# A change to a kernel

A Trainium2 kernel in Tile. Each change is traced through the code before it is run; then its result is given, and at the end why.

## The inputs

From the reference program:

~~~python
kernel_name = 'mk_gnn_preln_d2_gnn_128_32db7b'
~~~

The reference program's inputs, by name, type and shape:

~~~text
x: float32 [30000, 128]
src: int32 [960000]
dst: int32 [960000]
edge_type_32: int32 [960000]
edge_type_4: int32 [960000]
edge_weight1: float32 [960000, 1]
L0_gnn_basis1: float32 [8, 128, 128]
L0_gnn_coeff1: float32 [32, 8]
L0_gnn_bias1: float32 [128]
L0_gnn_basis2: float32 [8, 128, 128]
L0_gnn_coeff2: float32 [32, 8]
L0_gnn_bias2: float32 [128]
L1_gnn_Wk: float32 [4, 128, 128]
L1_gnn_bk: float32 [4, 128]
L1_gnn_Wq: float32 [4, 128, 128]
L1_gnn_bq: float32 [4, 128]
L1_gnn_Wv: float32 [4, 128, 128]
L1_gnn_bv: float32 [4, 128]
L1_gnn_Ws: float32 [4, 128, 128]
L1_gnn_b: float32 [4, 128]
~~~

## The kernel

This version passes the check below. Parts that the changes do not touch are left out, as marked.

~~~python
from contextlib import ExitStack
import concourse.bass as bass
import concourse.tile as tile
from concourse import mybir
from concourse._compat import with_exitstack
from concourse.bass import ds
from concourse.masks import make_identity
F32 = mybir.dt.float32
I32 = mybir.dt.int32
BF16 = mybir.dt.bfloat16
AF = mybir.ActivationFunctionType
ALU = mybir.AluOpType
# ... lines 13 to 16 left out
P = 128
D = 128
# ... lines 19 to 25 left out
B = 8
T = 4
TP = 128
NT = E // TP
G = 3
GE = G * TP
W = 32
NGR = NT // G
S = 5
SB = 5
NQ = 20
NS = NQ * SB
BEGINS = [NQ // 4 * q for q in range(1, 4)]
NGS = S * SB
NTS = NGS * G
NG = S * NS
TQ = -(-S * G // 4)
NI = NGR // NG
VB = 120
NPI = N // NI
PERIOD = NG * VB // NPI
LAG = 3 * VB
NX = N + LAG
# ... lines 49 to 54 stand in the diff
def rows_of(col, n):
    size = 1
# ... lines 57 to 62 stand in the diff
def kernel_body(
    ctx: ExitStack,
    tc: tile.TileContext,
    x: bass.AP,
    src: bass.AP,
    dst: bass.AP,
    et4: bass.AP,
    norm: bass.AP,
    first: bass.AP,
    first_st: bass.AP,
    dst_row: bass.AP,
    et32_row: bass.AP,
    et4_row: bass.AP,
    basis1: bass.AP,
    coeff1: bass.AP,
    bias1: bass.AP,
    basis2: bass.AP,
    coeff2: bass.AP,
    bias2: bass.AP,
    wk: bass.AP,
    bk: bass.AP,
    wq: bass.AP,
# ... lines 85 to 90 left out
):
    nc = tc.nc
    PSUM = bass.MemoryType.PSUM
    h0 = nc.dram_tensor("h0", (N, D), F32, kind="Internal").ap()
    h1 = nc.dram_tensor("h1", (NX, D), F32, kind="Internal").ap()
    agg1 = nc.dram_tensor("agg1", (NA, D), F32, kind="Internal").ap()
    agg2 = nc.dram_tensor("agg2", (NA, D), F32, kind="Internal").ap()
    ktab = nc.dram_tensor("ktab", (NX * T, D), F32, kind="Internal").ap()
    qvtab = nc.dram_tensor("qvtab", (NX * T, 2 * D), F32, kind="Internal").ap()
# ... lines 100 to 102 left out
    ce2 = nc.dram_tensor("ce2", (NI * NS, TP, S * G * B), F32, kind="Internal").ap()
# ... lines 104 to 111 left out
    consts = ctx.enter_context(tc.tile_pool(name="consts", bufs=1))
    ident = consts.tile([P, P], F32, name="ident")
    make_identity(nc, ident)
    icol = consts.tile([P, 1], F32, name="icol")
    nc.gpsimd.iota(icol, pattern=[[0, 1]], base=0, channel_multiplier=1,
                   allow_small_or_imprecise_dtypes=True)
    icol4 = consts.tile([P, 1], F32, name="icol4")
    for q in range(4):
        nc.gpsimd.iota(icol4[q * R:(q + 1) * R], pattern=[[0, 1]], base=0, channel_multiplier=1,
                       allow_small_or_imprecise_dtypes=True)
    irow = consts.tile([P, W], F32, name="irow")
    nc.gpsimd.iota(irow, pattern=[[1, W]], base=0, channel_multiplier=0,
# ... lines 124 to 128 left out
    basis = basis1, basis2
    coeff = consts.tile([P, 4, 2, B], F32, name="coeff")
# ... lines 131 to 134 left out
    def normalised(pool, xt, kn, name, p=P):
# ... lines 136 to 143 left out
        hn = pool.tile([p, kn, D], F32, name=f"{name}_hn")
        for k in range(kn):
            nc.vector.tensor_scalar(hn[:, k, :], xt[:, k, :], mv[:, k, 0:1], rs[:, k:k + 1],
                                    op0=ALU.subtract, op1=ALU.mult)
        return hn
    def step(table, i):
        return table[ds(i * (P * KN), P * KN), :].rearrange("(p k) d -> p k d", k=KN)
    state = ctx.enter_context(tc.tile_pool(name="state", bufs=1))
# ... lines 152 to 160 left out
    with tc.tile_pool(name="prep", bufs=2) as prep, tc.tile_pool(name="pre", bufs=4) as pre, \
            tc.tile_pool(name="prep_ps", bufs=1, space=PSUM) as prep_ps:
        lo = prep.tile([TP, CH], F32, name="lo", bufs=1)
        hi = prep.tile([TP, CH], F32, name="hi", bufs=1)
        def edge_chunk(c):
# ... lines 166 to 169 left out
            def load():
# ... lines 171 to 184 left out
            return load, less, lowest, highest
# ... lines 186 to 189 left out
        def load(i):
# ... lines 191 to 222 left out
        with tc.manual_schedule():
            between = edge_steps()
            for i in range(4):
                load(i)
# ... lines 227 to 229 left out
            for i in range(STEPS):
                load(i + 4)
# ... lines 232 to 239 left out
        nc.vector.tensor_scalar(bad[:, 1, :], hi, float(W - 1), None, op0=ALU.is_gt)
        nbad = prep.tile([TP, 1], F32, name="nbad", bufs=1)
        nc.vector.tensor_reduce(nbad, bad, AX.XY, ALU.add)
        at = prep.tile([NI, NG], I32, name="at", bufs=1)
        nc.sync.dma_start(at, first.rearrange("(i g) -> i g", i=NI))
        even = prep.tile([NI, NG], F32, name="even", bufs=1)
        nc.gpsimd.iota(even, pattern=[[-NPI // NG, NG]], base=N + LAG - LEAD - W,
                       channel_multiplier=-NPI, allow_small_or_imprecise_dtypes=True)
        nc.vector.tensor_tensor(even, at, even, ALU.is_gt)
# ... lines 249 to 255 left out
    def node_weights(nodew):
        wall = nodew.tile([P, 3, T, D], F32, name="wall")
        ball = nodew.tile([P, 3, T, D], F32, name="ball")
# ... lines 259 to 262 left out
        for w in (wall, ball):
            nc.vector.tensor_scalar(w[:, 2], w[:, 2], 1.0 / T, None, op0=ALU.mult)
        four = nodew.tile([P, T, D], F32, name="four")
        nc.sync.dma_start(four, ws.rearrange("t d f -> d t f"))
        wsm = nodew.tile([P, D], F32, name="wsm")
        nc.vector.tensor_reduce(wsm, four.rearrange("p t f -> p f t"), AX.X, ALU.add)
        nc.vector.tensor_scalar(wsm, wsm, 1.0 / T, None, op0=ALU.mult)
        return wall, ball, wsm
    def node_tables(pool, ps, wall, ball, hn, krows, qvrows):
        pt = ps.tile([P, P], F32, name="pt")
        nc.tensor.transpose(pt, hn, ident)
        hT = pool.tile([P, P], F32, name="hT")
        nc.scalar.activation(hT, pt, AF.Relu)
        kt = pool.tile([P, T, D], F32, name="kt")
        qvt = pool.tile([P, T, 2, D], F32, name="qvt")
        to = (kt, qvt[:, :, 0, :], qvt[:, :, 1, :])
        for a in range(3):
            pw = ps.tile([P, T, D], F32, name="pw", bufs=4)
            nc.tensor.matmul(pw.rearrange("p t f -> p (t f)"), lhsT=hT,
                             rhs=wall[:, a].rearrange("p t f -> p (t f)"), start=True, stop=True)
            if a == 1:
                nc.scalar.copy(to[a], pw)
            else:
                nc.vector.tensor_add(to[a], pw, ball[:, a])
        nc.scalar.dma_start(krows, kt.rearrange("p t f -> p (t f)"))
        nc.sync.dma_start(qvrows, qvt.rearrange("p t a f -> p (t a f)"))
        return hT
    knode = ktab.rearrange("(n t) f -> n (t f)", t=T)
    qvnode = qvtab.rearrange("(n t) f -> n (t f)", t=T)
    def sorted_path():
        for u in range(NPI // VB):
            late = min(g for g in range(NG)
# ... lines 295 to 315 stand in the diff
                                for n, step_ in extra(i, npool) if extra else ():
# ... lines 317 to 324 stand in the diff
                                        step()
                                run(i, io, pool, ps, cp, iw, ic, beside)
# ... lines 327 to 335 stand in the diff
                    tc.previous_stage_wait(engine)
            def stage_tile(io, name, array, dt, i, k, more=0):
                t = io.tile([TP, NTS + more], dt, name=name)
                nc.sync.dma_start(t, array[:, ds(i * (NQ * NTS) + k * NTS, NTS + more)])
                return t
            def firsts(io, i, k):
                t = io.tile([1, 32], I32, name="firsts")
                nc.sync.dma_start(t, first_st[ds(i * NQ + k, 1), :])
                return t
            def bases(t, engine):
                _, vals = nc.values_load_multi_w_load_instructions(
                    t[:, :NGS], engines=[engine],
                    min_val=0, max_val=N - 1, skip_runtime_bounds_check_because=IN_RANGE)
                return vals
            def edge_row(row, i, s, n):
                return bass.AP(tensor=row.tensor, offset=(i * NG + s * S) * GE,
                               ap=[[0, n], [GE, S], [1, GE]])
            def add_windows(po, base, s):
                for g in range(S):
                    to = agg[:, ds(base[s % SB * S + g], W)]
                    nc.vector.tensor_add(to, to, po[:, g, :])
            def rel_body(table, weights, second):
# ... lines 358 to 369 stand in the diff
                    stage = {}
                    er, oh, pc, ce, ce_next, ab, po, base = {}, {}, {}, {}, {}, {}, {}, {}
                    def loads(k):
                        stage[k] = [stage_tile(io, "idx", src, I32, i, k),
                                    stage_tile(io, "relc", reld, F32, i, k),
                                    firsts(io, i, k)]
                        if not second:
                            stage[k].append(
                                stage_tile(io, "nrm", norm, F32, i, k, 4 * TQ - S * G))
                    def types(s):
                        er[s] = pool.tile([P, TQ, TP], I32, name="er")
                        nc.sync.dma_start(
                            er[s].rearrange("p c e -> p (c e)"),
                            bass.AP(tensor=et32_row.tensor, offset=(i * NG + s * S) * GE,
                                    ap=[[TQ * TP, 4], [0, R], [1, TQ * TP]]))
                    def onehot(s):
                        oh[s] = pool.tile([P, TQ, TP], F32, name="oh")
                        nc.vector.tensor_scalar(oh[s], er[s], icol4, None, op0=ALU.is_equal)
                        at = TQ * 8 * B
                        pc[s] = cp[:TP, at:2 * at].rearrange("p (c q l b) -> p c q l b", c=TQ, q=4,
                                                             l=2)
                        for c in range(TQ):
                            nc.tensor.matmul(pc[s][:, c].rearrange("p q l b -> p (q l b)"),
                                             lhsT=oh[s][:, c, :],
                                             rhs=coeff.rearrange("p q l b -> p (q l b)"),
                                             start=True, stop=True)
                    def coefficients(s):
                        t0 = s % SB * S * G
                        nrm = stage[s // SB][-1][:, t0:t0 + 4 * TQ]
                        for to, l in ((ce, 0), (ce_next, 1)):
                            to[s] = pool.tile([TP, 4, TQ, B], F32, name=f"ce{l}")
                            nc.vector.tensor_mul(
                                to[s], pc[s][:, :, :, l].rearrange("p c q b -> p q c b"),
                                nrm.rearrange("p (q c) -> p q c", q=4).unsqueeze(3).to_broadcast(
                                    [TP, 4, TQ, B]))
                            to[s] = to[s].rearrange("p q c b -> p (q c) b")
                    def block_rows(s):
                        return ce2[ds(i * NS + s, 1)].rearrange("o p e -> (o p) e")
# ... lines 408 to 410 left out
                    def kept(s):
                        ce[s] = pool.tile([TP, S * G, B], F32, name="ce", bufs=4)
                        nc.sync.dma_start(ce[s].rearrange("p t b -> p (t b)"), block_rows(s))
                    def bases_out(s):
                        po[s] = pos[s % 2]
                        for b in range(B):
                            nc.tensor.matmul(po[s].rearrange("p s w -> p (s w)"),
                                             lhsT=bas[:, b, :],
                                             rhs=ab[s][:, b].rearrange("p s w -> p (s w)"),
                                             start=(b == 0), stop=(b == B - 1))
                    loads(0)
                    if second:
                        kept(0)
                        kept(1)
                    else:
                        types(0)
                        onehot(0)
                        coefficients(0)
                        types(1)
                        onehot(1)
                    for s in range(NS):
                        k = s // SB
                        if s % SB == 0:
                            if k in BEGINS:
                                tc.stage_boundary()
                            if k + 1 < NQ:
                                loads(k + 1)
                        if s % SB == 2 and k in (0, *BEGINS):
                            leave_stage()
                        idx, relc, start = stage[k][:3]
                        if s + 2 < NS:
                            (kept if second else types)(s + 2)
                        ab[s] = pool.tile([P, B, S, W], F32, name="ab")
                        t0 = s % SB * S * G
                        nc.vector.tensor_tensor(
                            hits, iw[:TP].unsqueeze(1).to_broadcast([TP, S * G, W]),
                            relc[:, t0:t0 + S * G].unsqueeze(2).to_broadcast([TP, S * G, W]),
# ... lines 448 to 478 stand in the diff
                    bases_out(NS - 1)
                    for s in (NS - 2, NS - 1):
                        add_windows(po[s], base[NQ - 1], s)
                return start
            def gate_body(i, io, pool, ps, cp, iw, ic, beside):
                stage = {}
                kb, oh, kw, sel, pk, qv, po, base, kbase = {}, {}, {}, {}, {}, {}, {}, {}, {}
                def loads(k):
                    stage[k] = [firsts(io, i, k)] + [stage_tile(io, *a, i, k) for a in (
                        ("qi", qidx, I32), ("relc", reld, F32))]
                def types(s):
                    kb[s] = pool.tile([P, S, GE], BF16, name="kb")
                    nc.sync.dma_start(kb[s], edge_row(kcode, i, s, P))
                def window(n):
                    k = n // NGS
                    if n % NGS == 0:
                        kbase[k] = bases(stage[k][0], SP)
                    kw[n] = pool.tile([P, D], F32, name="kw", bufs=10)
                    nc.sync.dma_start(kw[n], ktab[ds(kbase[k][n % NGS] * T, P), :])
                def onehot(s):
                    oh[s] = pool.tile([P, S, GE], F32, name="oh")
# ... lines 500 to 513 stand in the diff
                                         rhs=kw[n], start=True, stop=True)
                def sums(n):
# ... lines 516 to 522 stand in the diff
                                         rhs=sel[s][:, g * G + j, :],
# ... lines 524 to 533 stand in the diff
                        if k in BEGINS:
                            tc.stage_boundary()
                        if k + 1 < NQ:
                            loads(k + 1)
                    if g == 0 and s % SB == 2 and k in (0, *BEGINS):
# ... lines 539 to 569 stand in the diff
                    cols, rows = agg[:, ds(at, VB)], ds(at, VB)
                    got = {}
                    def load():
                        nc.sync.dma_start(xt, x[rows, :])
                    def relu():
                        nc.scalar.activation(r, cols, AF.Relu, bias=b1c)
                    def turn():
                        got["pr"] = ps.tile([P, 4 * D], F32, name="bank")[:VB, :D]
                        got["px"] = ps.tile([P, 4 * D], F32, name="bank")[:, :VB]
                        nc.tensor.transpose(got["pr"], r, ident)
                        nc.tensor.transpose(got["px"], xt, ident[:VB, :VB])
                    def copy():
                        nc.scalar.copy(h, got["pr"])
# ... lines 583 to 589 stand in the diff
                b4 = weights.tile([P, T], F32, name="b4")
                nc.scalar.dma_start(b4, bass.AP(tensor=bs.tensor, offset=bs.offset,
                                                ap=[[1, P], [D, T]]))
# ... lines 593 to 616 stand in the diff
                        nc.scalar.activation(rs, mv[:, 1:2], AF.Sqrt, bias=eps[:VB])
                    def norm_():
                        nc.vector.reciprocal(rs, rs)
# ... lines 620 to 631 stand in the diff
                    def biased(a, to):
                        def go():
                            pw = got[a].rearrange("p (t f) -> p t f", t=T)
                            if a == 1:
                                nc.scalar.copy(to, pw)
                            else:
                                nc.vector.tensor_add(to, pw, ball[:VB, a])
                        return go
                    def store(table, t):
                        def go():
                            nc.scalar.dma_start(
# ... lines 643 to 662 stand in the diff
                    def copy():
                        nc.scalar.copy(c, agg[:, ds(at, VB)])
                    def turn():
                        got["pr"] = ps.tile([VB, D], F32, name="pr")
                        nc.tensor.transpose(got["pr"], c, ident)
                    def back():
# ... lines 669 to 675 stand in the diff
                dr, er, kr = (pool.tile([size, GE], t, name=n) for n, t in (
                    ("dr", I32), ("er_row", I32), ("kr", F32)))
                kc = pool.tile([size, GE], BF16, name="kc")
                width = NQ * NTS // 4
                sx, ex = (pool.tile([TP, width], I32, name=n) for n in ("sx", "ex"))
                def part(h):
                    cols = ds(i * (NQ * NTS) + h * width, width)
                    def rows(array):
                        return bass.AP(tensor=array.tensor, offset=(i * NG + h * size) * GE,
                                       ap=[[GE, size], [1, GE]])
                    def load():
                        nc.sync.dma_start(dr, rows(dst_row))
                        nc.sync.dma_start(er, rows(et4_row))
                        nc.sync.dma_start(sx, src[:, cols])
                        nc.sync.dma_start(ex, et4[:, cols])
                    def less():
                        nc.vector.tensor_tensor(kr, dr, dr[:, 0:1].to_broadcast([size, GE]),
                                                ALU.subtract)
                        nc.vector.scalar_tensor_tensor(sx, sx, float(T), ex, op0=ALU.mult,
                                                       op1=ALU.add)
                    def typed():
                        nc.vector.scalar_tensor_tensor(kc, kr, float(T), er, op0=ALU.mult,
                                                       op1=ALU.add)
                    def store():
                        nc.scalar.dma_start(rows(kcode), kc)
                        nc.scalar.dma_start(qidx[:, cols], sx)
                    at = NGS + 1 + h * 10
# ... lines 703 to 710 stand in the diff
            diff = cs.tile([TP, TP], F32, name="diff")
            nc.gpsimd.iota(diff, pattern=[[1, TP]], base=0, channel_multiplier=-1,
                           allow_small_or_imprecise_dtypes=True)
            earlier = cs.tile([TP, TP], F32, name="earlier")
            nc.vector.tensor_scalar(earlier, diff, 0.0, None, op0=ALU.is_lt)
            spare = cs.tile([P, 1], F32, name="spare")
            nc.vector.tensor_scalar(spare, icol, float(NP), None, op0=ALU.add)
            b1 = cs.tile([P, D], F32, name="b1")
            nc.scalar.dma_start(b1, rows_of(bias1, P))
            b2 = cs.tile([P, D], F32, name="b2")
            nc.scalar.dma_start(b2, rows_of(bias2, P))
            with tc.tile_pool(name="sfill", bufs=3) as pre:
                for q in range(NA // P):
                    nc.scalar.dma_start(agg1[q * P:(q + 1) * P, :], b1)
                nc.scalar.dma_start(agg2[NP:, :], b2)
                nc.scalar.dma_start(out[NP:NA, :], b2)
                with tc.For_i(0, NP // (P * KN), 1) as i:
                    xt = pre.tile([P, KN, D], F32, name="xt")
                    nc.sync.dma_start(xt, step(x, i))
                    a = pre.tile([P, KN, D], F32, name="a")
                    nc.vector.tensor_add(a, xt, b2.unsqueeze(1).to_broadcast([P, KN, D]))
                    nc.sync.dma_start(step(agg2, i), a)
            def edges(pool, i, names):
                got = []
                for name, col, dt in names:
                    t = pool.tile([TP, G], dt, name=name)
                    nc.sync.dma_start(t, col[:, ds(i * G, G)])
                    got.append(t)
                return got
            def targets(pool, ps, di):
                dcol = pool.tile([TP, G], F32, name="dcol")
                nc.vector.tensor_copy(dcol, di)
                same = pool.tile([TP, G, TP], F32, name="same")
                seen = pool.tile([TP, G], F32, name="seen")
                scr = pool.tile([TP, TP], F32, name="scr")
                for j in range(G):
                    drow = ps.tile([TP, TP], F32, name="drow")
                    nc.tensor.transpose(drow, dcol[:, j:j + 1].to_broadcast([TP, TP]),
                                        ident[:TP, :TP])
# ... lines 750 to 762 left out
            def rel_conv(table, to, weights, cof, relu):
                bas = cs.tile([P, B, D], F32, name="bas", bufs=2)
                nc.scalar.dma_start(bas, weights.rearrange("b d f -> d b f"))
                with tc.tile_pool(name="slow", bufs=2) as pool, \
                        tc.tile_pool(name="slow_ps", bufs=1, space=PSUM) as ps, \
# ... lines 768 to 770 left out
                    hg = pool.tile([TP, G, D], F32, name="hg")
                    for j in range(G):
                        gather(hg[:, j, :], table, idx[:, j:j + 1])
                    if relu:
                        hr = pool.tile([TP, G, D], F32, name="hr")
                        nc.scalar.activation(hr, hg, AF.Relu)
                        hg = hr
# ... lines 778 to 783 left out
                    pc = ps.tile([TP, G, B], F32, name="pc")
# ... lines 785 to 787 left out
                    ce = pool.tile([TP, G, B], F32, name="ce")
                    nc.vector.tensor_mul(ce, pc, wc.unsqueeze(2).to_broadcast([TP, G, B]))
                    same, row = targets(pool, ps, di)
                    for j in range(G):
                        sb = pool.tile([TP, B, TP], F32, name="sb")
                        nc.vector.tensor_mul(
                            sb, same[:, j, :].unsqueeze(1).to_broadcast([TP, B, TP]),
                            ce[:, j, :].unsqueeze(2).to_broadcast([TP, B, TP]))
                        ab = pool.tile([P, B, TP], F32, name="ab")
                        for q in range(2):
                            half = slice(q * B // 2, (q + 1) * B // 2)
                            pa = ps.tile([P, B // 2, TP], F32, name="pa", bufs=2)
                            nc.tensor.matmul(pa.rearrange("p b w -> p (b w)"), lhsT=hg[:, j, :],
                                             rhs=sb[:, half, :].rearrange("p b w -> p (b w)"),
                                             start=True, stop=True)
                            nc.scalar.copy(ab[:, half, :], pa)
                        po = ps.tile([TP, D], F32, name="po")
                        for b in range(B):
                            nc.tensor.matmul(po, lhsT=ab[:, b, :], rhs=bas[:, b, :],
                                             start=(b == 0), stop=(b == B - 1))
                        o = pool.tile([TP, D], F32, name="o")
                        nc.scalar.copy(o, po)
                        scatter_add(to, row[:, j:j + 1], o)
            rel_conv(h0, agg1, basis[0], coeff[:R, 0, 0], False)
            rel_conv(agg1, agg2, basis[1], coeff[:R, 0, 1], True)
            with tc.tile_pool(name="snodew", bufs=1) as nodew, \
                    tc.tile_pool(name="snode", bufs=2) as node, \
                    tc.tile_pool(name="snode_ps", bufs=1, space=PSUM) as nps:
                wall, ball, wsm = node_weights(nodew)
                b4 = nodew.tile([P, T, D], F32, name="b4")
# ... lines 818 to 820 left out
                nc.vector.tensor_scalar(bsm, bsm, 1.0 / T, None, op0=ALU.mult)
                with tc.For_i(0, NB, 1) as i:
                    xt = node.tile([P, 1, D], F32, name="xt")
                    nc.sync.dma_start(xt[:, 0, :], agg2[ds(i * P, P), :])
                    hn = normalised(node, xt, 1, "snode")
                    hT = node_tables(node, nps, wall, ball, hn[:, 0, :], knode[ds(i * P, P), :],
                                     qvnode[ds(i * P, P), :])
                    po = nps.tile([P, D], F32, name="po")
                    nc.tensor.matmul(po, lhsT=hT, rhs=wsm, start=True, stop=True)
                    ot = node.tile([P, D], F32, name="ot")
                    nc.vector.tensor_add(ot, xt[:, 0, :], bsm)
                    nc.vector.tensor_add(ot, ot, po)
                    nc.scalar.dma_start(out[ds(i * P, P), :], ot)
            with tc.tile_pool(name="gslow", bufs=2) as pool, \
                    tc.tile_pool(name="gslow_ps", bufs=2, space=PSUM) as ps, \
# ... lines 836 to 839 left out
                nc.vector.scalar_tensor_tensor(qi, idx, float(T), e4, op0=ALU.mult, op1=ALU.add)
                ki = pool.tile([TP, G], I32, name="ki")
                nc.vector.scalar_tensor_tensor(ki, di, float(T), e4, op0=ALU.mult, op1=ALU.add)
                k = pool.tile([TP, G, D], F32, name="k")
                qv = pool.tile([TP, G, 2 * D], F32, name="qv")
                for j in range(G):
                    gather(qv[:, j, :], qvtab[:NP * T, :], qi[:, j:j + 1])
                    gather(k[:, j, :], ktab[:NP * T, :], ki[:, j:j + 1])
                s = pool.tile([TP, G, D], F32, name="s")
                nc.vector.tensor_add(s, k, qv[:, :, :D])
                eta = pool.tile([TP, G, D], F32, name="eta")
                nc.scalar.activation(eta, s, AF.Sigmoid)
                msg = pool.tile([TP, G, D], F32, name="msg")
                nc.vector.tensor_mul(msg, eta, qv[:, :, D:])
                same, row = targets(pool, ps, di)
                for j in range(G):
                    po = ps.tile([TP, D], F32, name="po")
                    nc.tensor.matmul(po, lhsT=same[:, j, :], rhs=msg[:, j, :], start=True,
                                     stop=True)
                    o = pool.tile([TP, D], F32, name="o")
                    nc.scalar.copy(o, po)
# ... lines 861 to 865 left out
def kernel(**inputs):
# ... lines 867 to 872 left out
    def by_tile(v):
        return np.ascontiguousarray(v.reshape(NT, TP).T)
# ... lines 875 to 877 left out
    first_st = np.zeros((NI * NQ, 32), np.int32)
    first_st[:, :NGS] = first.reshape(NI * NQ, NGS)
# ... lines 880 to 909 left out
    for name, v in arrays.items():
        v = np.ascontiguousarray(v)
        fed[f"in_{name}"] = v
        args.append(nc.dram_tensor(f"in_{name}", v.shape, mybir.dt.from_np(v.dtype),
                                   kind="ExternalInput").ap())
    args.append(nc.dram_tensor("out_x", (NX, D), F32, kind="ExternalOutput").ap())
# ... lines 916 to 919 left out
~~~

## The check

Each version is built for the chip and then run in the instruction-level simulator with its race detector on. The run must end, and the outputs must be finite and agree with the reference within bounds. A version can fail by a data race, a semaphore race, a deadlock, NaN or inf, wrong values, a read of memory that it has not written, or a refusal by the build. The simulator fills memory that was never written with NaN and refuses most reads of bytes that still belong to an earlier tile. Tile gives a tile its slot at its first write; tiles of one tag take their slots in the order in which the code first writes them, while other ready work may be reordered; a deadlock over slots is found when the kernel is built.

## Change 1, to the kernel above

~~~diff
--- before.py
+++ after.py
@@ -49,6 +49,8 @@
 LEAD = 2 * VB
 GAP = 8
 EPS = 1e-5
+AHEAD = 2
+WINDOWS = 6
 CH = 5
 PX, KX = 120, 10
 IN_RANGE = "destinations are node numbers, below N"
@@ -57,6 +59,11 @@
     for s in col.shape:
         size *= s
     return bass.AP(tensor=col.tensor, offset=col.offset, ap=[[0, n], [1, size]])
+class Corner:
+    def __init__(self, ap):
+        self.ap = ap
+    def tile(self, shape, dt, name):
+        return self.ap[:shape[0], :shape[1]]
 def column_of(row):
     return bass.AP(tensor=row.tensor, offset=row.offset, ap=[[1, row.shape[0]], [1, 1]])
 @with_exitstack
@@ -295,21 +302,27 @@
                        if min((g // S + 2) * S + S - 2, NG) > u * PERIOD)
             assert (u + 1) * VB - late * NPI // NG <= LEAD
         with ExitStack() as all_:
-            def edge_pass(name, body, after, banks, extra=None):
+            def edge_pass(name, body, after, banks, extra=None, rest=None):
                 with ExitStack() as held:
                     weights = held.enter_context(tc.tile_pool(name=f"{name}_w", bufs=1))
                     steps, start = after(weights), body(weights)
                     with tc.tile_pool(name=f"{name}_io", bufs=4) as io, \
                             tc.tile_pool(name=f"{name}", bufs=2) as pool, \
                             tc.tile_pool(name=f"{name}_n", bufs=1) as npool, \
-                            tc.tile_pool(name=f"{name}_nps", bufs=banks, space=PSUM) as nps, \
                             tc.tile_pool(name=f"{name}_c", bufs=1, space=PSUM) as cps, \
-                            tc.tile_pool(name=f"{name}_ps", bufs=2, space=PSUM) as ps:
+                            tc.tile_pool(name=f"{name}_ps", bufs=2, space=PSUM) as ps, \
+                            ExitStack() as more:
                         cp = cps.tile([P, 4 * D], F32, name="cp")
+                        if banks:
+                            nps = more.enter_context(
+                                tc.tile_pool(name=f"{name}_nps", bufs=banks, space=PSUM))
+                        else:
+                            nps = Corner(cp[:, D:2 * D])
+                        corner = cps.tile([P, 4 * D], F32, name="corner") if rest else None
                         iw, ic = cp[:, :W], cp[:, W:W + 1]
                         nc.vector.tensor_copy(iw, irow)
                         nc.vector.tensor_copy(ic, icol)
-                        run = start(cps)
+                        run = start(cps, cp)
                         with tc.For_i(0, NI, 1, iteration_sync="staggered") as i:
                             with tc.manual_schedule():
                                 todo = {}
@@ -317,8 +330,9 @@
                                     todo.setdefault(n, []).append(step_)
                                 for u in range(NPI // VB):
                                     at = i * -NPI + (N + LAG - (u + 1) * VB)
-                                    for n, step in steps(at, npool, nps, 2):
-                                        todo.setdefault(u * PERIOD + n, []).append(step)
+                                    for n, step in steps(at, npool, nps, 4, corner):
+                                        todo.setdefault(min(u * PERIOD + n, NG - 1),
+                                                        []).append(step)
                                 assert W < TQ * 8 * B and max(todo) < NG
                                 def beside(n):
                                     for step in todo.get(n, ()):
@@ -327,9 +341,10 @@
                     left = LAG // VB
                     with tc.tile_pool(name=f"{name}_l", bufs=left) as lpool, \
                             tc.tile_pool(name=f"{name}_lps", bufs=8, space=PSUM) as lps:
-                        for together in zip(*(steps(at, lpool, lps, left)
-                                              for at in range(0, LAG, VB))):
-                            for _, step in together:
+                        together = list(zip(*(steps(at, lpool, lps, left)
+                                              for at in range(0, LAG, VB))))
+                        for n in rest or range(len(together)):
+                            for _, step in together[n]:
                                 step()
             def leave_stage():
                 for engine in ENGINES:
@@ -358,12 +373,13 @@
                 def start(npool):
                     bas = npool.tile([P, B, D], F32, name="bas")
                     nc.scalar.dma_start(bas, weights.rearrange("b d f -> d b f"))
-                    def fixed(cps):
+                    def fixed(cps, cp):
                         n = S * W
                         pb = cps.tile([P, 4 * D], F32, name="pb")
                         pos = [pb[:, q * n:(q + 1) * n].rearrange("p (s w) -> p s w", s=S)
                                for q in range(2)]
-                        hits = cps.tile([TP, S * G, W], F32, name="hits")
+                        hits = (cp[:TP, W:W + S * G * W].rearrange("p (t w) -> p t w", w=W)
+                                if second else cps.tile([TP, S * G, W], F32, name="hits"))
                         return lambda *args: body(bas, pos, hits, *args)
                     return fixed
                 def body(bas, pos, hits, i, io, pool, ps, cp, iw, ic, beside):
@@ -448,31 +464,36 @@
                             ALU.is_equal)
                         for g in range(S):
                             t0 = (s % SB * S + g) * G
-                            hg = pool.tile([TP, G, D], F32, name="hg", bufs=5)
+                            hg = pool.tile([TP, G, D], F32, name="hg", bufs=7)
                             for j in range(G):
                                 gather(hg[:, j, :], table, idx[:, t0 + j:t0 + j + 1])
-                            pa = ps.tile([P, B, W], F32, name="pa", bufs=3)
-                            sb = pool.tile([TP, G, B, W], F32, name="sb", bufs=4)
+                            if g % 2 == 0:
+                                pa = ps.tile([P, 2, B, W], F32, name="pa", bufs=3)
+                            sb = pool.tile([TP, G, B, W], F32, name="sb", bufs=6)
                             of = slice(g * G, (g + 1) * G)
                             nc.vector.tensor_mul(
                                 sb, hits[:, of, :].unsqueeze(2).to_broadcast([TP, G, B, W]),
                                 ce[s][:, of, :].unsqueeze(3).to_broadcast([TP, G, B, W]))
                             for j in range(G):
-                                nc.tensor.matmul(pa.rearrange("p b w -> p (b w)"),
+                                nc.tensor.matmul(pa[:, g % 2].rearrange("p b w -> p (b w)"),
                                                  lhsT=hg[:, j, :],
                                                  rhs=sb[:, j].rearrange("p b w -> p (b w)"),
                                                  start=(j == 0), stop=(j == G - 1))
-                            nc.scalar.copy(ab[s][:, :, g, :], pa)
-                            if g == 1 and s:
-                                bases_out(s - 1)
-                            if g == 2 and not second and s + 1 < NS:
-                                coefficients(s + 1)
+                            if g % 2 or g == S - 1:
+                                nc.scalar.copy(
+                                    ab[s][:, :, g - g % 2:g + 1, :],
+                                    pa[:, :g % 2 + 1].rearrange("p g b w -> p b g w"))
+                            if g == 2:
+                                if s > 1:
+                                    add_windows(po[s - 2], base[(s - 2) // SB], s - 2)
+                                if s:
+                                    bases_out(s - 1)
+                                if not second and s + 1 < NS:
+                                    coefficients(s + 1)
+                                if not second and s + 2 < NS:
+                                    onehot(s + 2)
                             if g == 3 and not second:
                                 keep(s)
-                                if s + 2 < NS:
-                                    onehot(s + 2)
-                            if g == 3 and s > 1:
-                                add_windows(po[s - 2], base[(s - 2) // SB], s - 2)
                             if g == 3 and s % SB == 1:
                                 base[k] = bases(start, DVE)
                             beside(s * S + g)
@@ -500,14 +521,14 @@
                     nc.vector.tensor_tensor(oh[s], kb[s],
                                             ic.unsqueeze(2).to_broadcast([P, S, GE]),
                                             ALU.is_equal)
-                    sel[s] = pool.tile([TP, S * G, W], F32, name="sel", bufs=3)
+                    sel[s] = pool.tile([TP, S * G, W], F32, name="sel", bufs=4)
                     t0 = s % SB * S * G
                     relc = stage[s // SB][2][:, t0:t0 + S * G]
                     nc.vector.tensor_tensor(
                         sel[s], iw[:TP].unsqueeze(1).to_broadcast([TP, S * G, W]),
                         relc.unsqueeze(2).to_broadcast([TP, S * G, W]), ALU.is_equal)
                 def keys(n):
-                    pk[n] = ps.tile([TP, G, D], F32, name="pk", bufs=4)
+                    pk[n] = ps.tile([TP, G, D], F32, name="pk", bufs=AHEAD + 3)
                     for j in range(G):
                         nc.tensor.matmul(pk[n][:, j, :],
                                          lhsT=oh[n // S][:, n % S, j * TP:(j + 1) * TP],
@@ -516,7 +537,7 @@
                     s, g = n // S, n % S
                     if g == 0:
                         po[s] = ps.tile([P, S, W], F32, name="po")
-                    msg = pool.tile([TP, G, D], F32, name="msg", bufs=3)
+                    msg = pool.tile([TP, G, D], F32, name="msg", bufs=5)
                     nc.vector.tensor_mul(msg, pk[n], qv[n][:, :, 1, :])
                     for j in range(G):
                         nc.tensor.matmul(po[s][:, g, :], lhsT=msg[:, j, :],
@@ -524,10 +545,11 @@
                                          start=(j == 0), stop=(j == G - 1))
                 loads(0)
                 types(0)
-                for n in range(S):
+                for n in range(WINDOWS):
                     window(n)
                 onehot(0)
-                keys(0)
+                for n in range(AHEAD):
+                    keys(n)
                 for n in range(NG):
                     s, g, k = n // S, n % S, n // NGS
                     if n % NGS == 0:
@@ -539,31 +561,32 @@
                         leave_stage()
                     if g == 0 and s + 1 < NS:
                         types(s + 1)
-                    if n + S < NG:
-                        window(n + S)
-                    qv[n] = pool.tile([TP, G, 2, D], F32, name="qv", bufs=10)
+                    if n + WINDOWS < NG:
+                        window(n + WINDOWS)
+                    qv[n] = pool.tile([TP, G, 2, D], F32, name="qv", bufs=9)
                     t0 = n % NGS * G
                     for j in range(G):
                         gather(qv[n][:, j].rearrange("p a f -> p (a f)"), qvtab,
                                stage[k][1][:, t0 + j:t0 + j + 1])
-                    if n + 1 < NG:
-                        keys(n + 1)
+                    if n + AHEAD < NG:
+                        keys(n + AHEAD)
                     nc.vector.tensor_add(pk[n], pk[n], qv[n][:, :, 0, :])
                     nc.scalar.activation(pk[n], pk[n], AF.Sigmoid)
                     if n > 1:
                         sums(n - 2)
                     if g == 1 and s + 1 < NS:
                         onehot(s + 1)
-                    if g == 4 and s:
-                        add_windows(po[s - 1], base[(s - 1) // SB], s - 1)
+                    if g == 1 and s > 1:
+                        add_windows(po[s - 2], base[(s - 2) // SB], s - 2)
                     if g == 4 and s % SB == 0:
                         base[k] = bases(stage[k][0], DVE)
                     beside(n)
                 sums(NG - 2)
                 sums(NG - 1)
-                add_windows(po[NS - 1], base[NQ - 1], NS - 1)
+                for s in (NS - 2, NS - 1):
+                    add_windows(po[s], base[NQ - 1], s)
             def after_first(weights):
-                def steps(at, pool, ps, deep):
+                def steps(at, pool, ps, deep, corner=None):
                     xt = pool.tile([VB, D], F32, name="xt", bufs=deep)
                     r = pool.tile([P, VB], F32, name="r")
                     h = pool.tile([VB, D], F32, name="h")
@@ -583,7 +606,7 @@
                         nc.vector.tensor_scalar(cols, got["px"], b2c, None, op0=ALU.add)
                     def store():
                         nc.scalar.dma_start(h1[rows, :], h)
-                    return (0, load), (1, relu), (3, turn), (4, copy), (5, store)
+                    return (0, load), (1, relu), (3, turn), (9, copy), (9, store)
                 return steps
             def after_second(weights):
                 wall, ball, wsm = node_weights(weights)
@@ -593,24 +616,26 @@
                 bsc = weights.tile([P, 1], F32, name="bsc")
                 nc.vector.tensor_reduce(bsc, b4, AX.X, ALU.add)
                 nc.vector.tensor_scalar(bsc, bsc, 1.0 / T, None, op0=ALU.mult)
-                def steps(at, pool, ps, deep):
+                def steps(at, pool, ps, deep, corner=None):
                     cols, rows = agg[:, ds(at, VB)], ds(at, VB)
                     xs = pool.tile([P, VB], F32, name="xs", bufs=deep)
                     st = pool.tile([VB, 6], F32, name="st")
                     mv = pool.tile([VB, 2], F32, name="mv")
                     rs = pool.tile([VB, 1], F32, name="rs")
                     hn = pool.tile([VB, D], F32, name="hn")
-                    hT = pool.tile([P, VB], F32, name="hT")
+                    hT = pool.tile([P, VB], F32, name="hT", bufs=2)
                     kt = pool.tile([VB, T, D + GAP], F32, name="kt")[:, :, :D]
-                    qvt = pool.tile([VB, T, 2 * D + GAP], F32, name="qvt")[:, :, :2 * D]
+                    qvt = pool.tile([VB, T, 2 * D + GAP], F32, name="qvt", bufs=2)[:, :, :2 * D]
                     got = {}
-                    def bank(name, a, b):
-                        got[name] = ps.tile([P, 4 * D], F32, name="bank")[:a, :b]
+                    def small(name, a, b, place):
+                        got[name] = (ps.tile([P, 4 * D], F32, name="bank")[:a, :b]
+                                     if corner is None else
+                                     corner[:a, place * D:place * D + b])
                         return got[name]
                     def copy():
                         nc.scalar.copy(xs, cols)
                     def rows_():
-                        nc.tensor.transpose(bank("px", VB, D), xs, ident)
+                        nc.tensor.transpose(small("px", VB, D, 0), xs, ident)
                     def stats():
                         nc.vector.bn_stats(st, got["px"])
                         nc.vector.bn_aggr(mv, st)
@@ -620,12 +645,13 @@
                         nc.vector.tensor_scalar(hn, got["px"], mv[:, 0:1], rs, op0=ALU.subtract,
                                                 op1=ALU.mult)
                     def turn():
-                        nc.tensor.transpose(bank("pt", P, VB), hn, ident[:VB, :VB])
+                        nc.tensor.transpose(small("pt", P, VB, 1), hn, ident[:VB, :VB])
                     def relu():
                         nc.scalar.activation(hT, got["pt"], AF.Relu)
                     def weight(a):
                         def go():
-                            nc.tensor.matmul(bank(a, VB, T * D), lhsT=hT,
+                            got[a] = ps.tile([P, 4 * D], F32, name="bank")[:VB, :T * D]
+                            nc.tensor.matmul(got[a], lhsT=hT,
                                              rhs=wall[:, a].rearrange("p t f -> p (t f)"),
                                              start=True, stop=True)
                         return go
@@ -643,20 +669,20 @@
                                 table[rows, :].rearrange("p (t f) -> p t f", t=T), t)
                         return go
                     def part():
-                        nc.tensor.matmul(bank("po", P, VB), lhsT=wsm, rhs=hT, start=True,
+                        nc.tensor.matmul(small("po", P, VB, 2), lhsT=wsm, rhs=hT, start=True,
                                          stop=True)
                     def own():
                         nc.vector.scalar_tensor_tensor(cols, xs, bsc, got["po"], op0=ALU.add,
                                                        op1=ALU.add)
-                    return ((0, copy), (1, rows_), (2, stats), (3, norm_), (4, turn), (5, relu),
-                            (6, weight(0)), (6, weight(1)),
-                            (7, biased(0, kt)), (7, biased(1, qvt[:, :, :D])),
-                            (7, weight(2)), (7, part),
-                            (8, biased(2, qvt[:, :, D:])), (8, own), (8, store(knode, kt)),
-                            (9, store(qvnode, qvt)))
+                    return ((0, copy), (1, rows_), (7, stats), (7, norm_), (7, turn),
+                            (11, relu), (12, weight(0)), (12, part),
+                            (15, weight(1)), (17, biased(0, kt)), (17, own),
+                            (18, weight(2)), (18, store(knode, kt)),
+                            (20, biased(1, qvt[:, :, :D])), (23, biased(2, qvt[:, :, D:])),
+                            (24, store(qvnode, qvt)))
                 return steps
             def after_third(weights):
-                def steps(at, pool, ps, deep):
+                def steps(at, pool, ps, deep, corner=None):
                     c = pool.tile([P, VB], F32, name="c")
                     o = pool.tile([VB, D], F32, name="o")
                     got = {}
@@ -669,7 +695,7 @@
                         nc.scalar.copy(o, got["pr"])
                     def store():
                         nc.scalar.dma_start(out[ds(at, VB), :], o)
-                    return (1, copy), (3, turn), (4, back), (5, store)
+                    return (1, copy), (3, turn), (8, back), (9, store)
                 return steps
             def codes(i, pool):
                 size = NG // 4
@@ -703,8 +729,9 @@
                     return (at, load), (at + 5, less), (at + 6, typed), (at + 7, store)
                 return [step_ for h in range(4) for step_ in part(h)]
             edge_pass("c1", rel_body(h0, basis[0], False), after_first, 2, codes)
-            edge_pass("c2", rel_body(h1, basis[1], True), after_second, 2)
-            edge_pass("g", lambda weights: lambda cps: gate_body, after_third, 1)
+            edge_pass("c2", rel_body(h1, basis[1], True), after_second, 2,
+                      rest=(0, 1, 2, 3, 4, 5, 6, 9, 12, 8, 13, 11, 14, 15, 7, 10))
+            edge_pass("g", lambda weights: lambda cps, cp: gate_body, after_third, 0)
     def any_path():
         with ExitStack() as all_:
             cs = all_.enter_context(tc.tile_pool(name="slowc", bufs=1))
~~~

### Trace

1. Hunks in order.
- `AHEAD = 2`, `WINDOWS = 6`; class `Corner` returns slices of a fixed AP.
- `edge_pass`: `nps` is a pool or `Corner(cp[:, D:2 * D])`; `corner` is one PSUM bank when `rest` is set; `start(cps, cp)`.
- Loop: `deep` 2→4, positions clamped to `NG - 1`. Tail: order from `rest`.
- `fixed`: c2 `hits` moves into `cp`.
- `rel_body`: `hg` 7, `sb` 6, `pa` holds two groups; `add_windows`, `bases_out`, `coefficients`, `onehot` all at g == 2.
- `gate_body`: `sel` 4, `pk` 5, `msg` 5, `qv` 9; windows 6 ahead, keys 2 ahead; `add_windows` for s − 2 at g == 1.
- `after_first`, `after_second`, `after_third`: new positions; `small` uses `corner`; `hT`, `qvt` bufs 2; g pass `banks` 0.

2. Constants. NS = 100, NGS = 25, NG = 500, TQ = 4. E and N are left out. PERIOD = 60000 // NPI with NPI / VB blocks; the old last position 9 satisfied the assert. The removed `(g // S + 2) * S + S - 2` timing in the `late` assert was g == 3 for window s − 2; the new rel add is at g == 2, gate at g == 1 of s (group 5s' + 11 for window s', under 5s' + 13). Both adds stay inside the asserted bound.

3. PSUM banks (8, 2 KiB each). `pa` = 2·8·32·4 = 2048 B, one bank.
- c1: cp 1, pb 1, hits (15·32·4 = 1920 B) 1, nps 2, pa 3 = 8.
- c2: cp 1, corner 1, pb 1, nps 2, pa 3 = 8. `hits` occupies `cp` columns 32..512, exactly the bank end. It overwrites `ic` (column 32); `rel_body` reads `iw` only in the printed lines and uses `icol4` for its own one-hot, and `pc` (columns 256..512) is not made when `second`. No live data lost.
- g: cp 1, pk 5 (1536 B each, padded), po 2 (640 B) = 8, nps 0.
All fit.

4. `pa` pairing. g = 0 writes half 0 with `start=(j == 0)`, g = 1 writes half 1 with its own start. Does the second start damage half 0? The Trainium skill, "PSUM — Partial Sum Buffer", states that a first matmul clears written-bits over the bank but not data. Half 0's group has stopped, and only `nc.scalar.copy` reads it afterwards. g = 1 copies `ab[:, :, 0:2]` from `pa[:, :2]`; g = 3 copies 2:4; g = 4 copies 4:5 from `pa[:, :1]`, half 0 only, so the unwritten half is never read. Shapes [P, B, 2, W] match after `p g b w -> p b g w`.

5. `pos` bank `pb`. At g == 2 of s: `add_windows(po[s - 2])` reads `pos[s % 2]`, then `bases_out(s - 1)` writes `pos[(s - 1) % 2]`. `pos[s % 2]` is next written by `bases_out(s)` at s + 1, after its read. End: s = 99 adds 97, writes 98; the tail writes 99 and adds 98, 99. `base[0]` is set at s = 1, g = 3; first use s = 2, g = 2. `base[1]` at s = 6, first use for window 5 at s = 7. `coefficients(s + 1)` reads `pc` before `onehot(s + 2)` overwrites it, as written. `er[s + 2]` is loaded at the top of s.

6. `after_second` in the loop. `bank` tag, 2 slots: weight0 (12, read 17), weight1 (15, read 20), weight2 (18, needs weight0's slot, freed at 17, read 23). No cycle. `corner`: px columns 0..128, pt 128..248, po 256..376; each is one start-and-stop matmul, read at 7, 11, 17. Is a corner region overwritten by the next block before its read? px of u + 1 at PERIOD + 1 against 7, po at PERIOD + 12 against 17: safe for PERIOD > 6. `rs` Sqrt sits in `stats`, before `norm_`, both at 7 in tuple order. `kt` (1 slot) written 17, stored 18. `qvt` written 20, stored 24, two slots. `own` writes `cols` at 17 instead of 8; those columns belong to the block being retired, ahead of no window by the LEAD margin, whose proof concerns `copy` at 0. Do the next iteration's windows reach a late `own`? All steps clamp to 499 within the same iteration, in block order.

7. `after_first`: `turn` at 3 takes both `bank` slots, `copy` frees them at 9; the next `turn` at PERIOD + 3 must come later in program order, needing PERIOD ≥ 6 with tie order by u favouring the earlier block. The old schedule of c2 spanned 0..9 with single-slot tiles such as `hT` (5..7), which does not fix PERIOD. The added bufs = 2 on `hT` (11..18) and `qvt` (20..24) leave two blocks' overlap tolerated.

8. Tail of c2, LAG // VB = 3 blocks, 8 `bank` slots, `corner` None. `rest` is a permutation of 0..15. New tuple indices: 0 copy, 1 rows_, 2 stats, 3 norm_, 4 turn, 5 relu, 6 weight0, 7 part, 8 weight1, 9 biased0, 10 own, 11 weight2, 12 store k, 13 biased1, 14 biased2, 15 store qv.
Does `hT` deadlock? It has explicit `bufs=2` in `lpool`, whose default was `left` = 3. Step 5 writes `hT` for blocks 0, 1, 2. Block 2's `relu` needs a slot, freed only when block 0's `hT` has been read by weight0, weight1, weight2 and `part`.

9. Can block 0 run to `part` first? The tail is outside `manual_schedule`, so ready work reorders, but `bank` tiles are first written in code order: px0..2, pt0..2, w0 of blocks 0, 1, 2, then w1, w2, po. Block 0's weight1 must follow w0 of block 2, which reads `hT` of block 2. That `relu` waits for a release of block 0's or 1's `hT`, which waits for weight1 of that block, which comes behind w0 of block 2. Cycle: relu2 → release hT0 → weight1(0) → weight0(2) → relu2.

10. `qvt` with `bufs=2` in the tail: biased1 for block 2 needs block 0's store, which needs biased2(0), which needs weight2(0); `bank` order puts it after w1(2), whose write needs no `qvt`, and 8 slots suffice. That chain opens; only `hT` closes a cycle. `lpool.tile(..., bufs=2)` is the same call for both pools, with no `deep`.

11. Gate pass. `kw` 10 slots: window n + 6 issued while keys n + 2 reads: fits. `window(n + 6)` at n = 19 needs `stage[1]`, loaded at n = 0. `keys(n + 2)` for s + 1 first at g = 3, after `onehot(s + 1)` at g = 1. `pk` live n − 2..n + 2 = 5. `po[s]` is allocated in `sums(5s)` at n = 5s + 2; `po[s - 2]` is added at n = 5s + 1, one step before: 2 slots hold. `base[0]` set at n = 4. `Corner` gives `pr` at `cp` columns 128..256, clear of `iw`, `ic`; bank sharing with VectorE reads is serialised within the tensor. Written at 3, read at 8. The tail uses `lps`.

12. Weighing. Bank totals, pairing and gate rings close. The `hT` ring of two slots against three tail blocks forms a slot cycle on every schedule, given same-tag write order of `bank`. It is found at build, before any simulated race or value fault. The forecast is a deadlock in the c2 tail.

Verdict before the run: it deadlocks (chance of passing: 14 in 100).

### Result

The version deadlocked.

~~~text
DeadlockException: Deadlock detected!
Tile hT_26613 (needed by I-26648, InstActivation from kernel.py::650) is waiting for a slot of tag 'hT' (without tag= or offset=, a tile's tag is its name) of pool 'c2_l' (bufs=2); all of that tag's slots are held by hT_26597, hT_26605.
If the tiles on a line above must be live at the same time, raise bufs= for their tag or give some of them another tag.
  line 943, in kernel: with tile.TileContext(nc) as tc:
~~~

## Trying a fix

Steps 8 and 9 found this. The message's waiting `InstActivation` is block 2's `relu`; hT_26597 and hT_26605 are those of blocks 0 and 1, in `c2_l` (bufs=2). The tail needs three slots of `hT`; `qvt` carries the same literal and gets three too.

~~~diff
--- before.py
+++ after.py
@@ -624,7 +624,9 @@
                     rs = pool.tile([VB, 1], F32, name="rs")
                     hn = pool.tile([VB, D], F32, name="hn")
-                    hT = pool.tile([P, VB], F32, name="hT", bufs=2)
+                    held = deep if corner is None else 2
+                    hT = pool.tile([P, VB], F32, name="hT", bufs=held)
                     kt = pool.tile([VB, T, D + GAP], F32, name="kt")[:, :, :D]
-                    qvt = pool.tile([VB, T, 2 * D + GAP], F32, name="qvt", bufs=2)[:, :, :2 * D]
+                    qvt = pool.tile([VB, T, 2 * D + GAP], F32, name="qvt",
+                                    bufs=held)[:, :, :2 * D]
                     got = {}
                     def small(name, a, b, place):
~~~

In the tail `corner` is None and `deep` is `left`, 3, so each block has its own `hT` and `qvt`, the count that `lpool` gave before the change; SBUF there returns to the earlier total. The loop keeps two of each. The eight `bank` slots then turn over in code order. What remains is what the deadlock hid: the gate pass's larger rings in SBUF, and the later retirement steps, whose spacing rests on left-out sizes. Chance of passing: 77 in 100.

The patched version passed the check.

The run confirms that three slots each for `hT` and `qvt` in the tail let the build finish and the check pass; the patched version was not run on a chip. The patch cures the fault for the check and gives up no part of the change in the loop, where both tags keep two slots. The `qvt` half was not tested alone, so its need is not proven.

## Why change 1 failed

The case turns on the check's own rule that tiles of one tag are first written in the order in which the code writes them. It forbids moving block 0's `weight(1)` ahead of block 2's `weight(0)`, so no reordering of other ready work frees an `hT` slot. Before the change `hT` had no `bufs`, and the tail took `lpool`'s default, `left` = `LAG // VB` = 3, one slot per block.

On a chip. The build stops while the instructions are being ordered, so no program exists and nothing reaches a chip.

The trace in hindsight. Steps 8 and 9 decided it, and they hold. Step 2 is wrong to call the `late` timing `(g // S + 2) * S + S - 2` removed: that line is unchanged context in the diff, and only the adds moved. Step 10's "That chain opens" for `qvt` was not tested, since the patched version raises `qvt` together with `hT`. Steps 6 and 7 rested on PERIOD, which depends on the left-out N and E, and step 6's `own` on an assert that covers only the block start. The patched version keeps those positions, the bank totals and the gate rings, so its pass settles these doubts for the check only.

To carry over. When a helper that allocates tiles is called from both a loop pool and a tail pool, check any added fixed `bufs=` against each caller. A tail that issues one step for all blocks before the next needs one slot per block where the reads that would free an earlier block's tile come behind a same-tag write that itself waits for a later block's tile. Where those reads can run first, fewer slots can do.
